# A change to a kernel

A Trainium2 kernel in raw Bass. Each change is traced through the code before it is run; then its result is given, and at the end why.

## The inputs

From the reference program:

~~~python
kernel_name = 'mk_flamingo_gated_d2_seqx_r8_8bfa4c'
~~~

The reference program's inputs, by name, type and shape:

~~~text
x: float32 [4, 256, 256]
ctx_512: float32 [4, 256, 64]
g_xattn: float32 [2]
g_ffn: float32 [2]
L0_xattn_W_k: float32 [64, 64]
L0_xattn_b_k: float32 [64]
L0_xattn_ln_gamma: float32 [256]
L0_xattn_ln_beta: float32 [256]
L0_ffn_gate_w: float32 [1024, 256]
L0_ffn_gate_b: float32 [1024]
L0_ffn_val_w: float32 [1024, 256]
L0_ffn_val_b: float32 [1024]
L0_ffn_out_w: float32 [256, 1024]
L0_ffn_out_b: float32 [256]
L1_xattn_Wq: float32 [2048, 256]
L1_xattn_w_kc_q: float32 [16, 128, 192]
L1_xattn_w_kc_kv: float32 [16, 128, 64]
L1_xattn_W_qr: float32 [16, 192, 64]
L1_xattn_W_kr: float32 [16, 64, 64]
L1_xattn_Wo: float32 [256, 2048]
L1_ffn_gating_w: float32 [256, 8]
L1_ffn_w1: float32 [8, 256, 1024]
L1_ffn_b1: float32 [8, 1024]
L1_ffn_w2: float32 [8, 1024, 256]
L1_ffn_b2: float32 [8, 256]
~~~

## The kernel

This version passes the check below. Parts that the changes do not touch are left out, as marked.

~~~python
from contextlib import ExitStack
import numpy as np
import concourse.bass as bass
from concourse import mybir
ALU = mybir.AluOpType
ACT = mybir.ActivationFunctionType
AX = mybir.AxisListType
F32 = mybir.dt.float32
F16 = mybir.dt.float16
BF16 = mybir.dt.bfloat16
U32 = mybir.dt.uint32
P = 128
B, S, D = 4, 256, 256
T = B * S
NT = T // P
TPB = S // P
KC = D // P
DC = 64
FH = 4 * D
NH, HK, DCQ = 16, 128, 192
HALF = DCQ // 2
G = 4
NG = NH // G
QT = G * HALF // P
NGB = B * NG
NHB = B * NH
NE, TOPK, EH = 8, 2, 1024
MH = EH // P
CAP = -(-T * TOPK * 5 // (NE * 4))
SLOTS = NE * CAP
WS = 64.0
MAGIC = 12582912.0
PASSES = ((0, 0), (0, 1), (1, 0))
def program(nc, A, out):
    ctx = ExitStack()
    with ctx:
        def sb(name, shape, dt=F32):
            return ctx.enter_context(nc.sbuf_tensor(name, shape, dt))
        def sem(name):
            return ctx.enter_context(nc.semaphore(name))
        def carve(arena, kb):
            at = [0]
            def take(shape, dt=F32):
                n = int(np.prod(shape)) * (4 if dt in (F32, U32) else 2) // 4
                a = arena[:, at[0]:at[0] + n]
                at[0] += n
                assert at[0] <= kb * 256, (at[0], kb)
                if dt != F32:
                    a = a.bitcast(dt)
                if len(shape) == 2:
                    a = a.rearrange("p (a b) -> p a b", a=shape[0])
                if len(shape) == 3:
                    a = a.rearrange("p (a b c) -> p a b c", a=shape[0], b=shape[1])
                return a
            return take
        bank = [ctx.enter_context(nc.psum_tensor(f"bank{i}", [P, 512], F32)) for i in range(8)]
        x_sb = sb("x_sb", [P, NT, D])
# ... lines 58 to 66 left out
        tgf = sb("tgf", [P, 2])
# ... lines 68 to 83 left out
        kvt = [lp([T], F16) for _ in range(2)]
        kvr = [lp([NT, DC], F16) for _ in range(2)]
        lw = sb("lw", [P, 34 * 256])
        se = sb("se", [P, 69 * 256])
# ... lines 88 to 158 left out
        s3 = carve(se, 69)
        eraw = s3([2, KC * EH])
        we = [[s3([2, KC * EH], F16) for _ in range(2)] for _ in range(2)]
        b2b = s3([NE, D])
        rows = s3([NT, 2 * D], F16)
        yt4 = s3([KC, S])
        got = eraw.rearrange("p a b -> p (a b)").rearrange("p (t k) -> p t k", t=NT)
        w3 = carve(lw, 34)
        slots = w3([3, 2 * D], F16)
        bufT = w3([2, KC * CAP], F16)
        hs = [w3([MH, CAP], F16) for _ in range(2)]
        hr = w3([2, CAP])
        oe = w3([6, D])
# ... lines 172 to 176 left out
        iota8 = sb("iota8", [P, NE])
        spare = sb("spare", [P, 1])
# ... lines 179 to 182 left out
        v8 = sb("v8", [P, NT, 8])
        i8 = sb("i8", [P, NT, 8], U32)
        idf = sb("idf", [P, NT, TOPK])
        oh = sb("oh", [P, NT, TOPK, NE])
        ohs = sb("ohs", [P, NT, NE], BF16)
        pr = sb("pr", [P, NT, TOPK, NE])
        pos = sb("pos", [P, NT, TOPK])
        val = sb("val", [P, NT, TOPK])
        base = sb("base", [P, NT, TOPK])
        sl = sb("sl", [P, NT, TOPK])
        sl2 = sb("sl2", [P, NT, TOPK])
        scat = sb("scat", [P, NT * TOPK], U32)
        gi = sb("gi", [P, NT, TOPK])
        gidx = sb("gidx", [P, NT * TOPK], U32)
        ws = sb("ws", [P, NT])
        wn = sb("wn", [P, NT, TOPK])
        zero = kvt[0][:, 0:2 * D]
        buf_d = nc.dram_tensor("dispatch", (SLOTS + P, 2 * D), F16).ap()
        oe_d = nc.dram_tensor("expert_rows", (SLOTS, D), F32).ap()
        x_v = A["x"].rearrange("b (h p) d -> p (b h) d", p=P)
        out_v = out.rearrange("b (h p) d -> p (b h) d", p=P)
        d_x, d_c, d_k, d_w, d_gb = sem("d_x"), sem("d_c"), sem("d_k"), sem("d_w"), sem("d_gb")
        d_n, d_m, d_z, d_t = sem("d_n"), sem("d_m"), sem("d_z"), sem("d_t")
        d_e, d_b, d_zero, d_scat, d_slot = sem("d_e"), sem("d_b"), sem("d_zero"), sem("d_scat"), sem("d_slot")
        d_oe, d_got, d_out = [sem(f"d_oe{i}") for i in range(6)], [sem(f"d_got{t}") for t in range(NT)], sem("d_out")
        c_dve, c_pool, c_act = sem("c_dve"), sem("c_pool"), sem("c_act")
        s_init = sem("s_init")
        s_stat, s_rstd, s_upd = sem("s_stat"), sem("s_rstd"), sem("s_upd")
# ... lines 211 to 225 left out
                                                     sem("a_at"), sem("v_at"), sem("p_cx"))
        v_norm, p_ct, a_ct, v_ct, p_out = sem("v_norm"), sem("p_ct"), sem("a_ct"), sem("v_ct"), sem("p_out")
        v_y3, g_row, p_yT3, a_yT3, p_lg = sem("v_y3"), sem("g_row"), sem("p_yT3"), sem("a_yT3"), sem("p_lg")
        v_el, a_el, v_oh, p_pos, v_idx, v_gidx = sem("v_el"), sem("a_el"), sem("v_oh"), sem("p_pos"), sem("v_idx"), sem("v_gidx")
        a_we, v_we = sem("a_we"), sem("v_we")
        p_bT, a_bT, v_bT = sem("p_bT"), sem("a_bT"), sem("v_bT")
        p_h, a_h, v_h, g_h, p_oe, v_oe = sem("p_h"), sem("a_h"), sem("v_h"), sem("g_h"), sem("p_oe"), sem("v_oe")
        v_fin = sem("v_fin")
        UD = 5 * FH // 8
        NCONST = 16 * 13
        NSET = NH // 2 + NH + 8
        KB = NH // 2 + NH
        def unit(u):
            w = KC * DCQ if u < NH else D
            bk, st = bank[4 + u % 4][:, 0:w], st_sb[:, u % 2, 0:w]
            if u >= NH:
                return bk, st, [n[:, u - NH, :] for n in nn]
            bk, st = [x.rearrange("p (a b c) -> p a b c", a=KC, b=2) for x in (bk, st)]
            return bk, st, [m[:, :, :, u * HALF:(u + 1) * HALF] for m in m1]
        def tiles_at(n):
            g, h = n // G, n % G
            return [c for c in {2: [QT * (g + 2)], 3: [QT * (g + 2) + 1, QT * (g + 2) + 2]}.get(h, []) if c < QT * NGB]
        def routed(n, at):
            return [n // NH - 1] if n >= NH and n % NH == at else []
        def pair_of(b):
            return slice(TPB * b, TPB * b + TPB)
        block = ctx.enter_context(nc.Block())
        @block.sync
        def _(sp):
            for h in range(2):
                sp.dma_start(x_sb[:, 4 * h:4 * h + 4, :], x_v[:, 4 * h:4 * h + 4, :]).then_inc(d_x, 16)
            sp.dma_start(wraw[0].rearrange("p (a b) -> p a b", a=KC),
                         A["gate_wT"].rearrange("(a p) n -> p a n", p=P)).then_inc(d_w, 16)
# ... lines 259 to 271 left out
            sp.wait_ge(a_abs, 3)
            sp.dma_start(zl, A["ZL"].rearrange("a k n -> k a n")).then_inc(d_z, 16)
            sp.dma_start(zr, A["ZR"].rearrange("a k n -> k a n")).then_inc(d_z, 16)
            sp.wait_ge(s_init, 5)
            for i in range(SLOTS // P):
                sp.dma_start(buf_d[i * P:(i + 1) * P, :], zero).then_inc(d_zero, 16)
            sp.wait_ge(p_set, KB)
            sp.dma_start(cosq, A["cosq"]).then_inc(d_t, 16)
            sp.dma_start(sinq, A["sinq"]).then_inc(d_t, 16)
            sp.wait_ge(p_set, NSET)
            sp.wait_ge(v_fo, NT)
            sp.dma_start(b2b, A["b2"].partition_broadcast(P)).then_inc(d_b, 16)
            def weights(e):
                if e >= 1:
                    sp.wait_ge(v_we, 4 * e)
                sp.dma_start(eraw[:, 0, :].rearrange("p (a b) -> p a b", a=KC),
                             A["w1"][e].rearrange("(a p) n -> p a n", p=P)).then_inc(d_e, 16)
                sp.dma_start(eraw[:, 1, :].rearrange("p (a b) -> p a b", a=MH),
                             A["w2"][e].rearrange("(a p) n -> p a n", p=P)).then_inc(d_e, 16)
            def dispatched(e):
                if e == 0:
                    sp.wait_ge(d_scat, 16 * NT * TOPK)
                else:
                    sp.wait_ge(p_bT, 2 * e)
                sp.dma_start(slots[:, 0:2, :], buf_d[e * CAP:e * CAP + 2 * P, :].rearrange("(a p) c -> p a c", p=P))\
                    .then_inc(d_slot, 16)
                sp.dma_start(slots[0:CAP - 2 * P, 2, :], buf_d[e * CAP + 2 * P:(e + 1) * CAP, :]).then_inc(d_slot, 16)
            weights(0)
            weights(1)
            dispatched(0)
            for e in range(NE):
                if e + 1 < NE:
                    dispatched(e + 1)
                if e + 2 < NE:
                    weights(e + 2)
                for i in range(3):
                    k = 3 * e + i
                    w = min(P, CAP - P * i)
                    sp.wait_ge(v_oe, k + 1)
                    sp.dma_start(oe_d[e * CAP + P * i:e * CAP + P * i + w, :], oe[0:w, k % 6, :])\
                        .then_inc(d_oe[k % 6], 16)
            for t in range(NT):
                sp.wait_ge(v_fin, t + 1)
                sp.dma_start(out_v[:, t, :], x_sb[:, t, :]).then_inc(d_out, 16)
            sp.wait_ge(d_out, 16 * NT)
        @block.gpsimd
        def _(pool):
            chain = [0]
            def link(ins):
                chain[0] += 1
                ins.then_inc(c_pool, 1)
                pool.wait_ge(c_pool, chain[0])
            nc.gpsimd.memset(onesf[:, :], 1.0).then_inc(s_init, 1)
            nc.gpsimd.memset(onesb[:, :], 1.0).then_inc(s_init, 1)
            nc.gpsimd.memset(zero, 0.0).then_inc(s_init, 1)
            nc.gpsimd.memset(mhalf[:, :], -0.5).then_inc(s_init, 1)
            nc.gpsimd.memset(magic[:, :], MAGIC).then_inc(s_init, 1)
            pool.wait_ge(s_init, 5)
            def inv_std(a, b, stat, src, ve, dst, eps):
                link(nc.gpsimd.tensor_scalar(ve[:, a:b], src[:, a:b, 1], eps, None, ALU.add))
                nc.gpsimd.tensor_tensor(dst[:, a:b], ve[:, a:b], mhalf[:, a:b], ALU.pow).then_inc(stat, 1)
            pool.wait_ge(s_stat, 1)
            inv_std(0, NT, s_rstd, mv, vareps, rstd, 1e-5)
            for s in range(B + 1):
                if s < B:
                    pool.wait_ge(v_sst, s + 1)
                    inv_std(TPB * s, TPB * s + TPB, g_srs, mv2, ve2, rstd2, 1e-6)
                if s >= 1:
                    b = s - 1
                    pool.wait_ge(v_z, b + 1)
                    if b == 0:
                        pool.wait_ge(d_k, 96)
                    zz = z_sb[:, TPB * b:TPB * b + TPB, :]
                    link(nc.gpsimd.tensor_tensor(zz, zz, gab.unsqueeze(1).broadcast_to([P, TPB, D]), ALU.mult))
                    nc.gpsimd.tensor_tensor(zz, zz, beb.unsqueeze(1).broadcast_to([P, TPB, D]), ALU.add)\
                        .then_inc(g_z, 1)
            def set_low(u):
                pool.wait_ge(a_set, u + 1)
                _, src, dst = unit(u)
                nc.gpsimd.tensor_tensor(dst[1], src, dst[0], ALU.subtract).then_inc(g_set, 1)
            for u in range(KB // 2):
                set_low(u)
            pool.wait_ge(s_stat, 2)
            inv_std(0, NT, s_rstd, mv, vareps, rstd, 1e-5)
            for u in range(KB // 2, KB):
                set_low(u)
            def rows_std(b):
                pool.wait_ge(s_stat, 3 + b)
                inv_std(TPB * b, TPB * b + TPB, s_rstd, mv, vareps, rstd, 1e-5)
# ... lines 361 to 369 left out
            def rotate(c):
                pool.wait_ge(a_raw, c + 1)
                if c >= 2:
                    pool.wait_ge(g_rope, c - 1)
                r = raw[:, c % 2, :].rearrange("p (h s) -> p h s", h=2)
                sn = sinq[:, c % QT, :].rearrange("p (h s) -> p h s", h=2)
                o = t2[:, c % 2, :].rearrange("p (h s) -> p h s", h=2)
                nc.gpsimd.tensor_tensor(o[:, 0, :], r[:, 1, :], sn[:, 0, :], ALU.mult).then_inc(g_t2, 1)
                nc.gpsimd.tensor_tensor(o[:, 1, :], r[:, 0, :], sn[:, 1, :], ALU.mult).then_inc(g_t2, 1)
                pool.wait_ge(g_t2, 2 * c + 2)
                pool.wait_ge(v_t1, c + 1)
                if c >= QT:
                    pool.wait_ge(p_qz, c // QT)
                nc.gpsimd.tensor_tensor(rope[:, c % QT, :], t1[:, c % 2, :], t2[:, c % 2, :], ALU.add)\
                    .then_inc(g_rope, 1)
            def route_std(b):
                pool.wait_ge(s_stat, 3 + B + b)
                inv_std(TPB * b, TPB * b + TPB, s_rstd, mv, vareps, rstd, 1e-5)
            def route_rows(b):
                for t in (TPB * b, TPB * b + 1):
                    pool.wait_ge(v_y3, t + 1)
                    link(nc.gpsimd.tensor_copy(rows[:, t, 0:D], y_sb[:, t, :]))
                    nc.gpsimd.tensor_tensor(rows[:, t, D:2 * D], y_sb[:, t, :], rows[:, t, 0:D], ALU.subtract)\
                        .then_inc(g_row, 1)
            def route_out(b):
                pool.wait_ge(v_idx, b + 1)
                pool.wait_ge(g_row, TPB * (b + 1))
                for i in range(TPB * TOPK * b, TPB * TOPK * (b + 1)):
                    nc.gpsimd.indirect_dma_start(
                        out=buf_d[:, :], out_offset=bass.IndirectOffsetOnAxis(ap=scat[:, i:i + 1], axis=0),
                        in_=rows[:, i // TOPK, :], in_offset=None).then_inc(d_scat, 16)
            for c in range(2 * QT):
                rotate(c)
            for n in range(NHB):
# ... lines 404 to 411 left out
            route_std(B - 1)
            route_rows(B - 1)
            route_out(B - 1)
            for e in range(NE):
                for m in range(MH):
                    n = e * MH + m
                    pool.wait_ge(v_h, n + 1)
                    nc.gpsimd.tensor_tensor(hs[1][:, m, :], hr[:, n % 2, :], hs[0][:, m, :], ALU.subtract)\
                        .then_inc(g_h, 1)
            pool.wait_ge(v_we, 4 * NE)
            pool.wait_ge(a_we, 4 * NE)
            for r in range(6):
                pool.wait_ge(d_oe[r], 16 * NE // 2)
            pool.wait_ge(v_gidx, B)
            for i in range(NT * TOPK):
                nc.gpsimd.indirect_dma_start(
                    out=got[:, i // TOPK, (i % TOPK) * D:(i % TOPK + 1) * D], out_offset=None,
                    in_=oe_d[:, :], in_offset=bass.IndirectOffsetOnAxis(ap=gidx[:, i:i + 1], axis=0))\
                    .then_inc(d_got[i // TOPK], 16)
        @block.scalar
        def _(act):
            A_ = nc.scalar.activation
# ... lines 434 to 438 left out
            act.dma_start(bkb, A["b_k"].partition_broadcast(P)).then_inc(d_k, 16)
            act.dma_start(identf[:, :], A["identf"]).then_inc(d_c, 16)
            act.dma_start(ident16[:, :], A["ident16"]).then_inc(d_c, 16)
            act.dma_start(identb[:, :], A["identb"]).then_inc(d_c, 16)
            act.dma_start(gx[:, :], A["g_xattn"].partition_broadcast(P)).then_inc(d_c, 16)
            act.dma_start(gf[:, :], A["g_ffn"].partition_broadcast(P)).then_inc(d_c, 16)
            act.dma_start(ctx_n[:, :, :], A["ctx"].rearrange("(t p) d -> p t d", p=P)).then_inc(d_c, 16)
            act.dma_start(kcos[:, :, :], A["kcos"]).then_inc(d_c, 16)
            act.dma_start(ksin[:, :, :], A["ksin"]).then_inc(d_c, 16)
            act.dma_start(b1s[:, :], A["b1T"]).then_inc(d_c, 16)
            act.dma_start(gwt[:, :, :], A["gating_w"].rearrange("(a p) n -> p a n", p=P)).then_inc(d_c, 16)
            act.dma_start(trib[:, :], A["trib"]).then_inc(d_c, 16)
            act.dma_start(iota8[:, :], A["iota8"]).then_inc(d_c, 16)
            act.dma_start(spare[:, :], A["spare"]).then_inc(d_c, 16)
            act.wait_ge(d_c, NCONST)
            act.wait_ge(s_init, 5)
            act.wait_ge(d_k, 16 * 6)
            A_(tgx[:, :], gx[:, :], ACT.Tanh).then_inc(s_tanh, 1)
            A_(tgf[:, :], gf[:, :], ACT.Tanh).then_inc(s_tanh, 1)
            for i in range(2):
                act.wait_ge(p_kvT, i + 1)
# ... lines 460 to 481 left out
            for u in range(KB):
# ... lines 483 to 486 left out
                A_(st, src, ACT.Copy, scale=WS).then_inc(a_raws, 1)
                A_(dst[0], src, ACT.Copy, scale=WS).then_inc(a_set, 1)
            def key_side(u):
                act.wait_ge(p_set, KB + u + 1)
                A_(zp[:, 4 * u:4 * u + 4, :], bank[7][:, :].rearrange("p (a b) -> p a b", a=4), ACT.Copy)\
                    .then_inc(a_set, 1)
# ... lines 493 to 508 left out
                    act.wait_ge(v_qs2, t + 1)
                    A_(v_sb[:, t % 2, :], v_sb[:, t % 2, :], ACT.Identity, bias=magic[:, :], scale=qs2[:, t:t + 1])\
                        .then_inc(a_rnd, 1)
            act.wait_ge(d_zero, 16 * (SLOTS // P))
            for b in range(B):
                act.wait_ge(p_yT2, b + 1)
                A_(yth[:, :, b * S:(b + 1) * S], bank[b % 2][:, :].rearrange("p (a b) -> p a b", a=KC), ACT.Copy)\
# ... lines 516 to 518 left out
            for i in range(2):
                act.wait_ge(p_kr, i + 1)
                A_(kvt[0][:, 512 * i:512 * i + 512], bank[2 + i][:, :], ACT.Copy).then_inc(a_kr, 1)
            def raw_copy(c):
                act.wait_ge(p_qb, c + 1)
                if c == 0:
                    act.wait_ge(v_krl, 1)
                if c >= 2:
                    act.wait_ge(g_t2, 2 * (c - 1))
                A_(raw[:, c % 2, :], bank[c % 2][:, :], ACT.Copy).then_inc(a_raw, 1)
            def qz_high(g):
                act.wait_ge(p_qz, g + 1)
                if g >= 2:
                    act.wait_ge(p_sc, G * (g - 1))
                A_(qz[0][:, g % 2, :], bank[2][:, :], ACT.Copy).then_inc(a_qz, 1)
# ... lines 534 to 543 left out
            def at_high(n):
                act.wait_ge(p_at, n + 1)
                if n >= 2:
                    act.wait_ge(p_cx, n - 1)
                A_(at[0][:, n % 2, :], bank[5][:, :], ACT.Copy).then_inc(a_at, 1)
            def ct_high(g):
                act.wait_ge(p_ct, g + 1)
                if g >= 1:
                    act.wait_ge(p_out, g)
                A_(ct[0], bank[2][:, :], ACT.Copy).then_inc(a_ct, 1)
            def split_high(k):
                e, q = k // 4, k % 4
                act.wait_ge(d_e, 32 * (e + 1))
                if e >= 2:
                    act.wait_ge(p_oe, 3 * (e - 1))
                A_(we[q // 2][0][:, e % 2, (q % 2) * EH:(q % 2 + 1) * EH],
                   eraw[:, q // 2, (q % 2) * EH:(q % 2 + 1) * EH], ACT.Copy, scale=WS).then_inc(a_we, 1)
            def route_turned(b):
                act.wait_ge(p_yT3, b + 1)
                if b >= 1:
                    act.wait_ge(p_lg, b)
                A_(yt4, bank[0][:, :].rearrange("p (a b) -> p a b", a=KC), ACT.Copy).then_inc(a_yT3, 1)
            def route_exp(b):
                act.wait_ge(v_el, b + 1)
                A_(el[:, pair_of(b), :], el[:, pair_of(b), :], ACT.Exp).then_inc(a_el, 1)
# ... lines 569 to 594 left out
            def rows_high(e):
                act.wait_ge(p_bT, 2 * e + 1)
                if e >= 1:
                    act.wait_ge(p_h, MH * e)
                A_(bufT[:, 0, :], bank[0][:, :].bitcast(F16)[:, 0:KC * CAP], ACT.Copy).then_inc(a_bT, 1)
# ... lines 600 to 612 left out
        def _(dve):
            V = nc.vector
            chain = [0]
            def link(ins):
                chain[0] += 1
                ins.then_inc(c_dve, 1)
                dve.wait_ge(c_dve, chain[0])
            def normed(t, sig):
                V.tensor_scalar(y_sb[:, t, :], x_sb[:, t, :], mv[:, t, 0:1], rstd[:, t:t + 1],
                                ALU.subtract, ALU.mult).then_inc(sig, 1)
            def all_stats(k):
                for t in range(NT):
                    ins = V.bn_stats(stats[:, t, :], x_sb[:, t, :])
                link(ins)
                for t in range(NT):
                    ins = V.bn_aggr(mv[:, t, :], stats[:, t, :])
                ins.then_inc(s_stat, 1)
                dve.wait_ge(s_rstd, k)
# ... lines 631 to 638 left out
            def ternary(i, dst):
                if i == 0:
                    dve.wait_ge(p_abs, 1)
                    link(V.tensor_scalar(gw[:, :], bank[3][:, 0:3], 1.0 / (FH * D), 1e-5, ALU.mult, ALU.max))
                    V.tensor_scalar(thr[:, :], gw[:, :], 0.5, None, ALU.mult)
                    link(V.tensor_scalar(nthr[:, :], gw[:, :], -0.5, None, ALU.mult))
                link(V.tensor_scalar(dst, wraw[i], nthr[:, i:i + 1], None, ALU.is_lt))
                V.scalar_tensor_tensor(dst, wraw[i], thr[:, i:i + 1], dst, ALU.is_gt, ALU.subtract)\
                    .then_inc(v_tern, 1)
# ... lines 648 to 712 left out
            def stats_of(b):
                for t in (TPB * b, TPB * b + 1):
                    ins = V.bn_stats(stats[:, t, :], x_sb[:, t, :])
                link(ins)
                for t in (TPB * b, TPB * b + 1):
                    ins = V.bn_aggr(mv[:, t, :], stats[:, t, :])
                ins.then_inc(s_stat, 1)
            def norm_rows(b):
                dve.wait_ge(s_rstd, 3 + b)
                for t in (TPB * b, TPB * b + 1):
                    normed(t, v_y2)
# ... lines 724 to 787 left out
            def turn(c):
                dve.wait_ge(a_raw, c + 1)
                if c >= 2:
                    dve.wait_ge(g_rope, c - 1)
                V.tensor_tensor(t1[:, c % 2, :], bank[c % 2][:, :], cosq[:, c % QT, :], ALU.mult).then_inc(v_t1, 1)
            def qz_low(g):
                dve.wait_ge(a_qz, g + 1)
                V.tensor_tensor(qz[1][:, g % 2, :], bank[2][:, :], qz[0][:, g % 2, :], ALU.subtract).then_inc(v_qz, 1)
            def maxima(n):
                dve.wait_ge(p_sc, n + 1)
                if n >= 2:
                    dve.wait_ge(a_exp, TPB * (n - 1))
                V.tensor_reduce(nmax[:, n % 2, :], bank[3 + n % 2][:, :].rearrange("p (a b) -> p a b", a=TPB),
                                AX.X, ALU.max, negate=True).then_inc(v_max, 1)
            def at_low(n):
                dve.wait_ge(a_at, n + 1)
                V.tensor_tensor(at[1][:, n % 2, :], bank[5][:, :], at[0][:, n % 2, :], ALU.subtract).then_inc(v_at, 1)
# ... lines 805 to 814 left out
            def ct_low(g):
                dve.wait_ge(a_ct, g + 1)
                V.tensor_tensor(ct[1], bank[2][:, :], ct[0], ALU.subtract).then_inc(v_ct, 1)
            def update(b):
                dve.wait_ge(p_out, NG * (b + 1))
                ts = slice(TPB * b, TPB * b + TPB)
                V.scalar_tensor_tensor(x_sb[:, ts, :], bank[7][:, :].rearrange("p (a b) -> p a b", a=TPB), tgx1[:, 0:1],
                                       x_sb[:, ts, :], ALU.mult, ALU.add).then_inc(s_upd, 1)
            def split_low(k):
                e, q = k // 4, k % 4
                part = slice((q % 2) * EH, (q % 2 + 1) * EH)
                dve.wait_ge(a_we, k + 1)
                V.scalar_tensor_tensor(we[q // 2][1][:, e % 2, part], eraw[:, q // 2, part], WS,
                                       we[q // 2][0][:, e % 2, part], ALU.mult, ALU.subtract).then_inc(v_we, 1)
            def route_stats(b):
                dve.wait_ge(s_upd, 2 * NT + b + 1)
                stats_of(b)
            def route_norm(b):
                dve.wait_ge(s_rstd, 3 + B + b)
                for t in (TPB * b, TPB * b + 1):
                    normed(t, v_y3)
            def route_logits(b):
                ts = pair_of(b)
                dve.wait_ge(p_lg, b + 1)
                lg = bank[0][:, 0:TPB * NE].rearrange("p (a b) -> p a b", a=TPB)
                link(V.tensor_reduce(mx[:, ts], lg, AX.X, ALU.max))
                V.tensor_tensor(el[:, ts, :], lg, mx[:, ts].unsqueeze(2).broadcast_to([P, TPB, NE]), ALU.subtract)\
                    .then_inc(v_el, 1)
            def route_pick(b):
                ts = pair_of(b)
                dve.wait_ge(a_el, b + 1)
                link(V.tensor_reduce(es[:, ts], el[:, ts, :], AX.X, ALU.add))
                link(V.reciprocal(es[:, ts], es[:, ts]))
# ... lines 848 to 858 left out
                                          idf[:, ts, k].unsqueeze(2).broadcast_to([P, TPB, NE]), ALU.is_equal)
                link(ins)
                V.tensor_tensor(ohs[:, ts, :], oh[:, ts, 0, :], oh[:, ts, 1, :], ALU.add).then_inc(v_oh, 1)
            def route_place(b):
                ts = pair_of(b)
                js = slice(TPB * TOPK * b, TPB * TOPK * (b + 1))
                dve.wait_ge(p_pos, b + 1)
                cnt = bank[0][:, 0:TPB * NE].rearrange("p (a b) -> p a b", a=TPB)
                for k in range(TOPK):
                    ins = V.tensor_tensor(pr[:, ts, k, :], cnt, oh[:, ts, k, :], ALU.mult)
                link(ins)
                link(V.tensor_reduce(pos[:, ts, :], pr[:, ts, :, :], AX.X, ALU.add))
                V.tensor_scalar(val[:, ts, :], pos[:, ts, :], float(CAP), None, ALU.is_lt)
                link(V.tensor_scalar(base[:, ts, :], idf[:, ts, :], float(CAP), None, ALU.mult))
                link(V.tensor_tensor(sl[:, ts, :], pos[:, ts, :], base[:, ts, :], ALU.add))
                link(V.scalar_tensor_tensor(sl2[:, ts, :], sl[:, ts, :], spare[:, 0:1], val[:, ts, :],
                                            ALU.subtract, ALU.mult))
                V.tensor_scalar(scat[:, js], sl2[:, ts, :].rearrange("p a b -> p (a b)"), spare[:, 0:1], None, ALU.add)\
                    .then_inc(v_idx, 1)
                link(V.scalar_tensor_tensor(gi[:, ts, :], pos[:, ts, :], float(CAP - 1), base[:, ts, :],
                                            ALU.min, ALU.add))
                V.tensor_copy(gidx[:, js], gi[:, ts, :].rearrange("p a b -> p (a b)")).then_inc(v_gidx, 1)
                link(V.tensor_tensor(ws[:, ts], v8[:, ts, 0], v8[:, ts, 1], ALU.add))
                link(V.tensor_scalar(ws[:, ts], ws[:, ts], 1e-8, None, ALU.add))
                link(V.reciprocal(ws[:, ts], ws[:, ts]))
                link(V.tensor_tensor(wn[:, ts, :], v8[:, ts, 0:TOPK], ws[:, ts].unsqueeze(2).broadcast_to([P, TPB, TOPK]),
                                     ALU.mult))
                link(V.tensor_tensor(wn[:, ts, :], wn[:, ts, :], val[:, ts, :], ALU.mult))
                link(V.tensor_scalar(wn[:, ts, :], wn[:, ts, :], tgf[:, 1:2], None, ALU.mult))
            for g in range(2):
                for c in range(QT * g, QT * g + QT):
                    turn(c)
# ... lines 891 to 931 left out
            def rows_low(e):
                dve.wait_ge(p_bT, 2 * e + 2)
                if e >= 1:
                    dve.wait_ge(p_h, MH * e)
                V.tensor_copy(bufT[:, 1, :], bank[1][:, :].bitcast(F16)[:, 0:KC * CAP]).then_inc(v_bT, 1)
            rows_low(0)
            for e in range(NE):
                for m in range(MH):
                    n = e * MH + m
                    dve.wait_ge(a_h, n + 1)
# ... lines 942 to 944 left out
                        .then_inc(v_h, 1)
                if e + 1 < NE:
                    rows_low(e + 1)
                    for q in range(4):
                        split_low(4 * (e + 1) + q)
                for i in range(3):
                    k = 3 * e + i
                    w = min(P, CAP - P * i)
                    dve.wait_ge(p_oe, k + 1)
                    if k >= 6:
                        dve.wait_ge(d_oe[k % 6], 16 * (k // 6))
                    V.scalar_tensor_tensor(oe[0:w, k % 6, :], bank[5 + i][0:w, 0:D], 1.0 / (WS * WS), b2b[0:w, e, :],
                                           ALU.mult, ALU.add).then_inc(v_oe, 1)
            for t in range(NT):
                dve.wait_ge(d_got[t], 16 * TOPK)
                link(V.scalar_tensor_tensor(x_sb[:, t, :], got[:, t, 0:D], wn[:, t, 0:1], x_sb[:, t, :],
                                            ALU.mult, ALU.add))
                V.scalar_tensor_tensor(x_sb[:, t, :], got[:, t, D:2 * D], wn[:, t, 1:2], x_sb[:, t, :],
                                       ALU.mult, ALU.add).then_inc(v_fin, 1)
        @block.tensor
        def _(pe):
            M = nc.tensor.matmul
            TR = nc.tensor.transpose
# ... lines 968 to 974 left out
            ins.then_inc(p_kv, 1)
            pe.wait_ge(d_c, NCONST)
            for s in range(B + 1):
                if s < B:
# ... lines 979 to 1004 left out
                        ins = M(bank[b % 2][:, it * S:(it + 1) * S], outT[0:DC, t * P:(t + 1) * P],
                                kvT0[0:DC, b * S:(b + 1) * S], start=True, stop=True)
                    ins.then_inc(p_sim, 1)
            pe.wait_ge(s_init, 5)
            pe.wait_ge(a_abs, 3)
            M(bank[3][:, 0:3], onesf[:, :], wabs[:, :], start=True, stop=True).then_inc(p_abs, 1)
            pe.wait_ge(a_oT, B)
# ... lines 1012 to 1028 left out
            def key_side(u):
                if u == 0:
                    pe.wait_ge(d_z, 32)
                pe.wait_ge(a_set, KB + u)
                for j in range(4):
                    k = 4 * u + j
                    ins = M(bank[7][:, j * P:(j + 1) * P], zl[:, k, :], zr[:, 2 * (k // 8) + j // 2, :],
                            start=True, stop=True)
                ins.then_inc(p_set, 1)
            def turn_q(t):
                pe.wait_ge(v_q, t + 1)
                if t >= 1:
                    pe.wait_ge(a_qT, t)
                for kc in range(KC):
                    ins = TR(bank[0][:, 0:P].bitcast(BF16)[:, kc * P:(kc + 1) * P], q_sb[:, t, kc * P:(kc + 1) * P],
                             identb[:, :])
                ins.then_inc(p_qT, 1)
# ... lines 1046 to 1146 left out
            def turn_scores(n):
                pe.wait_ge(a_exp, TPB * (n + 1))
                if n >= 1:
                    pe.wait_ge(v_at, n)
                for st in range(TPB):
                    for lt in range(TPB):
                        ins = TR(bank[5][:, lt * S + st * P:lt * S + (st + 1) * P],
                                 e_sb[:, n % 2, st * S + lt * P:st * S + (lt + 1) * P], identf[:, :])
                ins.then_inc(p_at, 1)
# ... lines 1156 to 1169 left out
            def turn_context(g):
                pe.wait_ge(v_norm, g + 1)
                pe.wait_ge(v_qz, min(g + 3, NGB))
                for st in range(TPB):
                    for pair in range(2):
                        ins = TR(bank[2][:, pair * S + st * P:pair * S + (st + 1) * P],
                                 cxn[:, st * S + pair * P:st * S + (pair + 1) * P], identf[:, :])
                ins.then_inc(p_ct, 1)
# ... lines 1178 to 1191 left out
            def route_turn(b):
                pe.wait_ge(v_y3, TPB * (b + 1))
                pe.wait_ge(v_t1, min(QT * (NG * (b + 1) + 3), QT * NGB))
                for it in range(TPB):
                    for kc in range(KC):
                        ins = TR(bank[0][:, kc * S + it * P:kc * S + (it + 1) * P],
                                 y_sb[:, TPB * b + it, kc * P:(kc + 1) * P], identf[:, :])
                ins.then_inc(p_yT3, 1)
            def route_logits(b):
                pe.wait_ge(a_yT3, b + 1)
                pe.wait_ge(v_t1, min(QT * (NG * (b + 1) + 4), QT * NGB))
                for t in range(TPB):
                    for kc in range(KC):
                        ins = M(bank[0][:, t * NE:(t + 1) * NE], yt4[:, kc, t * P:(t + 1) * P], gwt[:, kc, :],
                                start=(kc == 0), stop=(kc == KC - 1))
                ins.then_inc(p_lg, 1)
# ... lines 1208 to 1304 left out
def tables():
    def rot(length, dim):
        inv = (1.0 / np.float32(10000.0) ** (np.arange(0, dim, 2, dtype=np.float32) / np.float32(dim))).astype(np.float32)
        f = np.arange(length, dtype=np.float32)[:, None] * inv[None, :]
        return np.repeat(np.sin(f), 2, axis=-1), np.repeat(np.cos(f), 2, axis=-1)
# ... lines 1310 to 1316 left out
    ks = ks * np.where(np.arange(DC) < DC // 2, -1.0, 1.0).astype(np.float32)
    kcos, ksin = [t.reshape(TPB, P, DC).transpose(1, 0, 2).astype(np.float32) for t in (kc, ks)]
    eye = np.eye(P, dtype=np.float32)
    return {
        "cosq": cosq, "sinq": sinq, "kcos": kcos, "ksin": ksin, "identf": eye, "ident16": eye.astype(np.float16),
        "identb": eye.astype(mybir.dt.np(BF16)), "trib": np.triu(np.ones((P, P), np.float32), 1).astype(mybir.dt.np(BF16)),
        "spare": SLOTS + np.arange(P, dtype=np.float32).reshape(P, 1), "iota8": np.tile(np.arange(NE, dtype=np.float32), (P, 1)),
    }
def kernel(**inputs):
    import concourse.bacc as bacc
    from concourse.bass_utils import run_bass_kernel_spmd
    a = {k: np.asarray(v) for k, v in inputs.items()}
    zl = np.zeros((NG, 2, 4, 2, DC, P), np.float32)
    zr = np.zeros((NH // 2, 2, DC, 2, DC), np.float32)
    for g in range(NG):
        for half in range(2):
            for j in range(4):
                t, pair = (j + 1) // 2, j // 2
                for row in range(P):
                    h, i = divmod(t * P + row, HALF)
                    if h // 2 == pair:
                        zl[g, half, j, h % 2, :, row] = a["L1_xattn_W_qr"][G * g + h, half * HALF + i, :]
    for h in range(NH):
        zr[h // 2, h % 2, :, h % 2, :] = a["L1_xattn_W_kr"][h].T
    arrays = {
        "x": a["x"], "ctx": a["ctx_512"].reshape(T, DC), "ctxT": a["ctx_512"].reshape(T, DC).T,
        "g_xattn": a["g_xattn"], "g_ffn": a["g_ffn"],
        "W_kT": a["L0_xattn_W_k"].T, "b_k": a["L0_xattn_b_k"], "ln_gamma": a["L0_xattn_ln_gamma"],
        "ln_beta": a["L0_xattn_ln_beta"],
        "gate_wT": a["L0_ffn_gate_w"].T, "gate_b": a["L0_ffn_gate_b"], "val_wT": a["L0_ffn_val_w"].T,
        "val_b": a["L0_ffn_val_b"], "out_wT": a["L0_ffn_out_w"].T, "out_b": a["L0_ffn_out_b"],
        "Wq": a["L1_xattn_Wq"], "w_kc_q": a["L1_xattn_w_kc_q"], "w_kc_kv": a["L1_xattn_w_kc_kv"],
        "WoT": a["L1_xattn_Wo"].T, "ZL": zl.reshape(NG * 2 * 4, P, P), "ZR": zr.reshape(NH // 2, P, P),
        "gating_w": a["L1_ffn_gating_w"], "w1": a["L1_ffn_w1"], "w2": a["L1_ffn_w2"],
        "b1T": a["L1_ffn_b1"].reshape(NE * MH, P).T, "b2": a["L1_ffn_b2"],
        **tables(),
    }
    nc = bacc.Bacc("TRN2", target_bir_lowering=False, num_devices=1)
    feeds, aps = {}, {}
    for name, v in arrays.items():
        v = np.ascontiguousarray(v)
        feeds[f"in_{name}"] = v
        aps[name] = nc.dram_tensor(f"in_{name}", v.shape, mybir.dt.from_np(v.dtype), kind="ExternalInput").ap()
    out = nc.dram_tensor("out_x", (B, S, D), F32, kind="ExternalOutput").ap()
    program(nc, aps, out)
    r = run_bass_kernel_spmd(nc, [feeds], core_ids=[0])
    return r.results[0]["out_x"]
~~~

## The check

Each version is built for the chip and then run in the instruction-level simulator with its race detector on. The run must end, and the outputs must be finite and agree with the reference within bounds. A version can fail by a data race, a semaphore race, a deadlock, NaN or inf, wrong values, a read of memory that it has not written, or a refusal by the build. The simulator fills memory that was never written with NaN and refuses most reads of bytes that still belong to an earlier tile.

## Change 1, to the kernel above

~~~diff
--- before.py
+++ after.py
@@ -28,6 +28,7 @@
 MH = EH // P
 CAP = -(-T * TOPK * 5 // (NE * 4))
 SLOTS = NE * CAP
+RW = 2 * D + 2 * (1 + NE)
 WS = 64.0
 MAGIC = 12582912.0
 PASSES = ((0, 0), (0, 1), (1, 0))
@@ -160,11 +161,18 @@
         eraw = s3([2, KC * EH])
         we = [[s3([2, KC * EH], F16) for _ in range(2)] for _ in range(2)]
         b2b = s3([NE, D])
-        rows = s3([NT, 2 * D], F16)
+        rows_w = s3([NT * RW // 2])
+        rows = rows_w.bitcast(F16).rearrange("p (t c) -> p t c", t=NT)
+        rows_u = rows_w.bitcast(U32).rearrange("p (t c) -> p t c", t=NT)
+        rows_tok = rows_u[:, :, D]
+        rows_wt = rows_w.rearrange("p (t c) -> p t c", t=NT)[:, :, D + 1:D + 1 + NE]
         yt4 = s3([KC, S])
-        got = eraw.rearrange("p a b -> p (a b)").rearrange("p (t k) -> p t k", t=NT)
         w3 = carve(lw, 34)
-        slots = w3([3, 2 * D], F16)
+        slots_w = w3([3 * RW // 2])
+        slots = slots_w.bitcast(F16).rearrange("p (i c) -> p i c", i=3)
+        slots_u = slots_w.bitcast(U32).rearrange("p (i c) -> p i c", i=3)
+        slots_tok = slots_u[:, :, D]
+        slots_wt = slots_w.rearrange("p (i c) -> p i c", i=3)[:, :, D + 1:D + 1 + NE]
         bufT = w3([2, KC * CAP], F16)
         hs = [w3([MH, CAP], F16) for _ in range(2)]
         hr = w3([2, CAP])
@@ -192,19 +200,19 @@
         sl = sb("sl", [P, NT, TOPK])
         sl2 = sb("sl2", [P, NT, TOPK])
         scat = sb("scat", [P, NT * TOPK], U32)
-        gi = sb("gi", [P, NT, TOPK])
-        gidx = sb("gidx", [P, NT * TOPK], U32)
+        wsel = sb("wsel", [P, NT, TOPK, NE])
+        tokid = sb("tokid", [P, NT], U32)
+        wslot = sb("wslot", [P, NE, 3])
+        tslot = sb("tslot", [P, NE, 3], U32)
         ws = sb("ws", [P, NT])
         wn = sb("wn", [P, NT, TOPK])
-        zero = kvt[0][:, 0:2 * D]
-        buf_d = nc.dram_tensor("dispatch", (SLOTS + P, 2 * D), F16).ap()
-        oe_d = nc.dram_tensor("expert_rows", (SLOTS, D), F32).ap()
+        buf_d = nc.dram_tensor("dispatch", (SLOTS + P, RW // 2), U32).ap()
         x_v = A["x"].rearrange("b (h p) d -> p (b h) d", p=P)
-        out_v = out.rearrange("b (h p) d -> p (b h) d", p=P)
+        out_v = out[0:T, :].rearrange("(t p) d -> p t d", p=P)
         d_x, d_c, d_k, d_w, d_gb = sem("d_x"), sem("d_c"), sem("d_k"), sem("d_w"), sem("d_gb")
         d_n, d_m, d_z, d_t = sem("d_n"), sem("d_m"), sem("d_z"), sem("d_t")
         d_e, d_b, d_zero, d_scat, d_slot = sem("d_e"), sem("d_b"), sem("d_zero"), sem("d_scat"), sem("d_slot")
-        d_oe, d_got, d_out = [sem(f"d_oe{i}") for i in range(6)], [sem(f"d_got{t}") for t in range(NT)], sem("d_out")
+        d_add, d_out = [sem(f"d_add{i}") for i in range(6)], sem("d_out")
         c_dve, c_pool, c_act = sem("c_dve"), sem("c_pool"), sem("c_act")
         s_init = sem("s_init")
         s_stat, s_rstd, s_upd = sem("s_stat"), sem("s_rstd"), sem("s_upd")
@@ -226,13 +234,12 @@
                                                      sem("a_at"), sem("v_at"), sem("p_cx"))
         v_norm, p_ct, a_ct, v_ct, p_out = sem("v_norm"), sem("p_ct"), sem("a_ct"), sem("v_ct"), sem("p_out")
         v_y3, g_row, p_yT3, a_yT3, p_lg = sem("v_y3"), sem("g_row"), sem("p_yT3"), sem("a_yT3"), sem("p_lg")
-        v_el, a_el, v_oh, p_pos, v_idx, v_gidx = sem("v_el"), sem("a_el"), sem("v_oh"), sem("p_pos"), sem("v_idx"), sem("v_gidx")
+        v_el, a_el, v_oh, p_pos, v_idx, v_meta = sem("v_el"), sem("a_el"), sem("v_oh"), sem("p_pos"), sem("v_idx"), sem("v_meta")
         a_we, v_we = sem("a_we"), sem("v_we")
         p_bT, a_bT, v_bT = sem("p_bT"), sem("a_bT"), sem("v_bT")
         p_h, a_h, v_h, g_h, p_oe, v_oe = sem("p_h"), sem("a_h"), sem("v_h"), sem("g_h"), sem("p_oe"), sem("v_oe")
-        v_fin = sem("v_fin")
         UD = 5 * FH // 8
-        NCONST = 16 * 13
+        NCONST = 16 * 14
         NSET = NH // 2 + NH + 8
         KB = NH // 2 + NH
         def unit(u):
@@ -272,9 +279,8 @@
             sp.wait_ge(a_abs, 3)
             sp.dma_start(zl, A["ZL"].rearrange("a k n -> k a n")).then_inc(d_z, 16)
             sp.dma_start(zr, A["ZR"].rearrange("a k n -> k a n")).then_inc(d_z, 16)
-            sp.wait_ge(s_init, 5)
-            for i in range(SLOTS // P):
-                sp.dma_start(buf_d[i * P:(i + 1) * P, :], zero).then_inc(d_zero, 16)
+            for i in range(SLOTS // (2 * CAP)):
+                sp.dma_start(buf_d[2 * CAP * i:2 * CAP * (i + 1), :], A["empty"]).then_inc(d_zero, 16)
             sp.wait_ge(p_set, KB)
             sp.dma_start(cosq, A["cosq"]).then_inc(d_t, 16)
             sp.dma_start(sinq, A["sinq"]).then_inc(d_t, 16)
@@ -293,27 +299,25 @@
                     sp.wait_ge(d_scat, 16 * NT * TOPK)
                 else:
                     sp.wait_ge(p_bT, 2 * e)
-                sp.dma_start(slots[:, 0:2, :], buf_d[e * CAP:e * CAP + 2 * P, :].rearrange("(a p) c -> p a c", p=P))\
+                    sp.wait_ge(v_meta, e)
+                sp.dma_start(slots_u[:, 0:2, :], buf_d[e * CAP:e * CAP + 2 * P, :].rearrange("(a p) c -> p a c", p=P))\
                     .then_inc(d_slot, 16)
-                sp.dma_start(slots[0:CAP - 2 * P, 2, :], buf_d[e * CAP + 2 * P:(e + 1) * CAP, :]).then_inc(d_slot, 16)
+                sp.dma_start(slots_u[0:CAP - 2 * P, 2, :], buf_d[e * CAP + 2 * P:(e + 1) * CAP, :]).then_inc(d_slot, 16)
             weights(0)
             weights(1)
-            dispatched(0)
+            for b in range(B):
+                sp.wait_ge(s_upd, 2 * NT + b + 1)
+                if b == B - 1:
+                    dispatched(0)
+                sp.dma_start(out_v[:, pair_of(b), :], x_sb[:, pair_of(b), :]).then_inc(d_out, 16)
             for e in range(NE):
                 if e + 1 < NE:
                     dispatched(e + 1)
                 if e + 2 < NE:
                     weights(e + 2)
-                for i in range(3):
-                    k = 3 * e + i
-                    w = min(P, CAP - P * i)
-                    sp.wait_ge(v_oe, k + 1)
-                    sp.dma_start(oe_d[e * CAP + P * i:e * CAP + P * i + w, :], oe[0:w, k % 6, :])\
-                        .then_inc(d_oe[k % 6], 16)
-            for t in range(NT):
-                sp.wait_ge(v_fin, t + 1)
-                sp.dma_start(out_v[:, t, :], x_sb[:, t, :]).then_inc(d_out, 16)
-            sp.wait_ge(d_out, 16 * NT)
+            sp.wait_ge(d_out, 16 * B)
+            for r in range(6):
+                sp.wait_ge(d_add[r], 16 * NE // 2)
         @block.gpsimd
         def _(pool):
             chain = [0]
@@ -323,10 +327,9 @@
                 pool.wait_ge(c_pool, chain[0])
             nc.gpsimd.memset(onesf[:, :], 1.0).then_inc(s_init, 1)
             nc.gpsimd.memset(onesb[:, :], 1.0).then_inc(s_init, 1)
-            nc.gpsimd.memset(zero, 0.0).then_inc(s_init, 1)
             nc.gpsimd.memset(mhalf[:, :], -0.5).then_inc(s_init, 1)
             nc.gpsimd.memset(magic[:, :], MAGIC).then_inc(s_init, 1)
-            pool.wait_ge(s_init, 5)
+            pool.wait_ge(s_init, 4)
             def inv_std(a, b, stat, src, ve, dst, eps):
                 link(nc.gpsimd.tensor_scalar(ve[:, a:b], src[:, a:b, 1], eps, None, ALU.add))
                 nc.gpsimd.tensor_tensor(dst[:, a:b], ve[:, a:b], mhalf[:, a:b], ALU.pow).then_inc(stat, 1)
@@ -394,10 +397,12 @@
             def route_out(b):
                 pool.wait_ge(v_idx, b + 1)
                 pool.wait_ge(g_row, TPB * (b + 1))
+                if b == 0:
+                    pool.wait_ge(d_zero, 16 * (SLOTS // (2 * CAP)))
                 for i in range(TPB * TOPK * b, TPB * TOPK * (b + 1)):
                     nc.gpsimd.indirect_dma_start(
                         out=buf_d[:, :], out_offset=bass.IndirectOffsetOnAxis(ap=scat[:, i:i + 1], axis=0),
-                        in_=rows[:, i // TOPK, :], in_offset=None).then_inc(d_scat, 16)
+                        in_=rows_u[:, i // TOPK, :], in_offset=None).then_inc(d_scat, 16)
             for c in range(2 * QT):
                 rotate(c)
             for n in range(NHB):
@@ -412,22 +417,28 @@
             route_std(B - 1)
             route_rows(B - 1)
             route_out(B - 1)
+            def add_rows(e, i):
+                k = 3 * e + i
+                w = min(P, CAP - P * i)
+                pool.wait_ge(v_oe, k + 1)
+                if k == 0:
+                    pool.wait_ge(d_out, 16 * B)
+                if i == 0 and e >= 1:
+                    for r in range(3):
+                        pool.wait_ge(d_add[(3 * (e - 1) + r) % 6], 16 * ((e - 1) // 2 + 1))
+                nc.gpsimd.indirect_dma_start(
+                    out=out[:, :], out_offset=bass.IndirectOffsetOnAxis(ap=tslot[0:w, e, i:i + 1], axis=0),
+                    in_=oe[0:w, k % 6, :], in_offset=None, compute_op=ALU.add).then_inc(d_add[k % 6], 16)
             for e in range(NE):
                 for m in range(MH):
                     n = e * MH + m
                     pool.wait_ge(v_h, n + 1)
                     nc.gpsimd.tensor_tensor(hs[1][:, m, :], hr[:, n % 2, :], hs[0][:, m, :], ALU.subtract)\
                         .then_inc(g_h, 1)
-            pool.wait_ge(v_we, 4 * NE)
-            pool.wait_ge(a_we, 4 * NE)
-            for r in range(6):
-                pool.wait_ge(d_oe[r], 16 * NE // 2)
-            pool.wait_ge(v_gidx, B)
-            for i in range(NT * TOPK):
-                nc.gpsimd.indirect_dma_start(
-                    out=got[:, i // TOPK, (i % TOPK) * D:(i % TOPK + 1) * D], out_offset=None,
-                    in_=oe_d[:, :], in_offset=bass.IndirectOffsetOnAxis(ap=gidx[:, i:i + 1], axis=0))\
-                    .then_inc(d_got[i // TOPK], 16)
+                    if e >= 1 and m in (2, 4, 6):
+                        add_rows(e - 1, m // 2 - 1)
+            for i in range(3):
+                add_rows(NE - 1, i)
         @block.scalar
         def _(act):
             A_ = nc.scalar.activation
@@ -450,8 +461,9 @@
             act.dma_start(trib[:, :], A["trib"]).then_inc(d_c, 16)
             act.dma_start(iota8[:, :], A["iota8"]).then_inc(d_c, 16)
             act.dma_start(spare[:, :], A["spare"]).then_inc(d_c, 16)
+            act.dma_start(tokid[:, :], A["tokid"]).then_inc(d_c, 16)
             act.wait_ge(d_c, NCONST)
-            act.wait_ge(s_init, 5)
+            act.wait_ge(s_init, 4)
             act.wait_ge(d_k, 16 * 6)
             A_(tgx[:, :], gx[:, :], ACT.Tanh).then_inc(s_tanh, 1)
             A_(tgf[:, :], gf[:, :], ACT.Tanh).then_inc(s_tanh, 1)
@@ -509,7 +521,6 @@
                     act.wait_ge(v_qs2, t + 1)
                     A_(v_sb[:, t % 2, :], v_sb[:, t % 2, :], ACT.Identity, bias=magic[:, :], scale=qs2[:, t:t + 1])\
                         .then_inc(a_rnd, 1)
-            act.wait_ge(d_zero, 16 * (SLOTS // P))
             for b in range(B):
                 act.wait_ge(p_yT2, b + 1)
                 A_(yth[:, :, b * S:(b + 1) * S], bank[b % 2][:, :].rearrange("p (a b) -> p a b", a=KC), ACT.Copy)\
@@ -859,6 +870,18 @@
                                           idf[:, ts, k].unsqueeze(2).broadcast_to([P, TPB, NE]), ALU.is_equal)
                 link(ins)
                 V.tensor_tensor(ohs[:, ts, :], oh[:, ts, 0, :], oh[:, ts, 1, :], ALU.add).then_inc(v_oh, 1)
+                link(V.tensor_tensor(ws[:, ts], v8[:, ts, 0], v8[:, ts, 1], ALU.add))
+                link(V.tensor_scalar(ws[:, ts], ws[:, ts], 1e-8, None, ALU.add))
+                link(V.reciprocal(ws[:, ts], ws[:, ts]))
+                link(V.tensor_scalar(ws[:, ts], ws[:, ts], tgf[:, 1:2], None, ALU.mult))
+                link(V.tensor_tensor(wn[:, ts, :], v8[:, ts, 0:TOPK], ws[:, ts].unsqueeze(2).broadcast_to([P, TPB, TOPK]),
+                                     ALU.mult))
+                for k in range(TOPK):
+                    ins = V.tensor_tensor(wsel[:, ts, k, :], oh[:, ts, k, :],
+                                          wn[:, ts, k].unsqueeze(2).broadcast_to([P, TPB, NE]), ALU.mult)
+                link(ins)
+                V.tensor_copy(rows_tok[:, ts], tokid[:, ts])
+                link(V.tensor_tensor(rows_wt[:, ts, :], wsel[:, ts, 0, :], wsel[:, ts, 1, :], ALU.add))
             def route_place(b):
                 ts = pair_of(b)
                 js = slice(TPB * TOPK * b, TPB * TOPK * (b + 1))
@@ -875,16 +898,6 @@
                                             ALU.subtract, ALU.mult))
                 V.tensor_scalar(scat[:, js], sl2[:, ts, :].rearrange("p a b -> p (a b)"), spare[:, 0:1], None, ALU.add)\
                     .then_inc(v_idx, 1)
-                link(V.scalar_tensor_tensor(gi[:, ts, :], pos[:, ts, :], float(CAP - 1), base[:, ts, :],
-                                            ALU.min, ALU.add))
-                V.tensor_copy(gidx[:, js], gi[:, ts, :].rearrange("p a b -> p (a b)")).then_inc(v_gidx, 1)
-                link(V.tensor_tensor(ws[:, ts], v8[:, ts, 0], v8[:, ts, 1], ALU.add))
-                link(V.tensor_scalar(ws[:, ts], ws[:, ts], 1e-8, None, ALU.add))
-                link(V.reciprocal(ws[:, ts], ws[:, ts]))
-                link(V.tensor_tensor(wn[:, ts, :], v8[:, ts, 0:TOPK], ws[:, ts].unsqueeze(2).broadcast_to([P, TPB, TOPK]),
-                                     ALU.mult))
-                link(V.tensor_tensor(wn[:, ts, :], wn[:, ts, :], val[:, ts, :], ALU.mult))
-                link(V.tensor_scalar(wn[:, ts, :], wn[:, ts, :], tgf[:, 1:2], None, ALU.mult))
             for g in range(2):
                 for c in range(QT * g, QT * g + QT):
                     turn(c)
@@ -934,7 +947,15 @@
                 if e >= 1:
                     dve.wait_ge(p_h, MH * e)
                 V.tensor_copy(bufT[:, 1, :], bank[1][:, :].bitcast(F16)[:, 0:KC * CAP]).then_inc(v_bT, 1)
+            def slot_meta(e):
+                w = CAP - 2 * P
+                dve.wait_ge(d_slot, 32 * (e + 1))
+                V.tensor_copy(wslot[:, e, 0:2], slots_wt[:, 0:2, e])
+                V.tensor_copy(wslot[0:w, e, 2:3], slots_wt[0:w, 2:3, e])
+                V.tensor_copy(tslot[:, e, 0:2], slots_tok[:, 0:2])
+                V.tensor_copy(tslot[0:w, e, 2:3], slots_tok[0:w, 2:3]).then_inc(v_meta, 1)
             rows_low(0)
+            slot_meta(0)
             for e in range(NE):
                 for m in range(MH):
                     n = e * MH + m
@@ -945,6 +966,7 @@
                         .then_inc(v_h, 1)
                 if e + 1 < NE:
                     rows_low(e + 1)
+                    slot_meta(e + 1)
                     for q in range(4):
                         split_low(4 * (e + 1) + q)
                 for i in range(3):
@@ -952,15 +974,11 @@
                     w = min(P, CAP - P * i)
                     dve.wait_ge(p_oe, k + 1)
                     if k >= 6:
-                        dve.wait_ge(d_oe[k % 6], 16 * (k // 6))
-                    V.scalar_tensor_tensor(oe[0:w, k % 6, :], bank[5 + i][0:w, 0:D], 1.0 / (WS * WS), b2b[0:w, e, :],
-                                           ALU.mult, ALU.add).then_inc(v_oe, 1)
-            for t in range(NT):
-                dve.wait_ge(d_got[t], 16 * TOPK)
-                link(V.scalar_tensor_tensor(x_sb[:, t, :], got[:, t, 0:D], wn[:, t, 0:1], x_sb[:, t, :],
-                                            ALU.mult, ALU.add))
-                V.scalar_tensor_tensor(x_sb[:, t, :], got[:, t, D:2 * D], wn[:, t, 1:2], x_sb[:, t, :],
-                                       ALU.mult, ALU.add).then_inc(v_fin, 1)
+                        dve.wait_ge(d_add[k % 6], 16 * (k // 6))
+                    link(V.scalar_tensor_tensor(oe[0:w, k % 6, :], bank[5 + i][0:w, 0:D], 1.0 / (WS * WS), b2b[0:w, e, :],
+                                                ALU.mult, ALU.add))
+                    V.tensor_scalar(oe[0:w, k % 6, :], oe[0:w, k % 6, :], wslot[0:w, e, i:i + 1], None, ALU.mult)\
+                        .then_inc(v_oe, 1)
         @block.tensor
         def _(pe):
             M = nc.tensor.matmul
@@ -1005,7 +1023,7 @@
                         ins = M(bank[b % 2][:, it * S:(it + 1) * S], outT[0:DC, t * P:(t + 1) * P],
                                 kvT0[0:DC, b * S:(b + 1) * S], start=True, stop=True)
                     ins.then_inc(p_sim, 1)
-            pe.wait_ge(s_init, 5)
+            pe.wait_ge(s_init, 4)
             pe.wait_ge(a_abs, 3)
             M(bank[3][:, 0:3], onesf[:, :], wabs[:, :], start=True, stop=True).then_inc(p_abs, 1)
             pe.wait_ge(a_oT, B)
@@ -1317,10 +1335,13 @@
     ks = ks * np.where(np.arange(DC) < DC // 2, -1.0, 1.0).astype(np.float32)
     kcos, ksin = [t.reshape(TPB, P, DC).transpose(1, 0, 2).astype(np.float32) for t in (kc, ks)]
     eye = np.eye(P, dtype=np.float32)
+    empty = np.zeros((2 * CAP, RW // 2), np.uint32)
+    empty[:, D] = T + np.arange(2 * CAP) % CAP
     return {
         "cosq": cosq, "sinq": sinq, "kcos": kcos, "ksin": ksin, "identf": eye, "ident16": eye.astype(np.float16),
         "identb": eye.astype(mybir.dt.np(BF16)), "trib": np.triu(np.ones((P, P), np.float32), 1).astype(mybir.dt.np(BF16)),
-        "spare": SLOTS + np.arange(P, dtype=np.float32).reshape(P, 1), "iota8": np.tile(np.arange(NE, dtype=np.float32), (P, 1)),
+        "spare": SLOTS + np.arange(P, dtype=np.float32).reshape(P, 1), "tokid": np.arange(T, dtype=np.uint32).reshape(NT, P).T, "empty": empty,
+        "iota8": np.tile(np.arange(NE, dtype=np.float32), (P, 1)),
     }
 def kernel(**inputs):
     import concourse.bacc as bacc
@@ -1357,7 +1378,7 @@
         v = np.ascontiguousarray(v)
         feeds[f"in_{name}"] = v
         aps[name] = nc.dram_tensor(f"in_{name}", v.shape, mybir.dt.from_np(v.dtype), kind="ExternalInput").ap()
-    out = nc.dram_tensor("out_x", (B, S, D), F32, kind="ExternalOutput").ap()
+    out = nc.dram_tensor("out_x", (T + CAP, D), F32, kind="ExternalOutput").ap()
     program(nc, aps, out)
     r = run_bass_kernel_spmd(nc, [feeds], core_ids=[0])
-    return r.results[0]["out_x"]
+    return r.results[0]["out_x"][:T].reshape(B, S, D)
~~~

### Trace

1. Hunks in order.
- `RW = 2*D + 2*(1+NE)` is added, which is 530 F16, or 265 words.
- `rows` and `slots` become views of `rows_w` and `slots_w`, with a token word at 256 and weight words at 257..264. `got` goes.
- `gi`, `gidx`, `zero`, `oe_d` go. `wsel`, `tokid`, `wslot`, `tslot` come. `buf_d` becomes U32, and `out` gets T+CAP rows.
- Semaphores: `d_oe`, `d_got`, `v_gidx`, `v_fin` go. `d_add[6]`, `v_meta` come. `NCONST` counts 14.
- SP: `buf_d` is filled from `A["empty"]`. `dispatched` waits `v_meta`. `out` is seeded from `x_sb`.
- Pool: one memset fewer, `s_init` 4, a `d_zero` wait, `add_rows`.
- ACT: a `tokid` load, and the `d_zero` wait is removed.
- DVE: weights move to `route_pick`, plus `slot_meta` and a scaling of `oe`. The final combine goes.
- PE: `s_init` 4. Host: `empty`, `tokid`, slicing of the result.

2. Space. CAP = 10240/32 = 320 and SLOTS = 2560. The `s3` arena holds 4096 + 8192 + 2048 + 8·265 (2120) + 512 = 16968 words of 17664. The printed `w3` parts are 795 + 640 + 2560 + 640 + 1536 = 6171 of 8704. Separate tensors grow by 512+32+96+96-128 = 608 bytes. `yt4` moves 72 words up. What other phases keep there is in omitted declarations, so the alias is not decided by print.

3. Views. 3·530//2 = 795 words; bitcast to F16 gives 1590, split by 3 gives 530. The row pitch of 1060 bytes is 4-byte aligned. `rows_wt` covers 257..264, ending exactly at 265. `rows[:, t, 0:2*D]` covers words 0..255, disjoint from the token word. The Pool row writes and the DVE metadata writes interleave in bytes but never share one.

4. Constants. The visible `d_c` loads are identf, ident16, identb, gx, gf, ctx, kcos, ksin, b1s, gwt, trib, iota8, spare: 13. `tokid` makes 14, matching `NCONST = 16 * 14`. No wait of DVE's own on these constants is printed. `tokid[p,t] = 128t+p` agrees with `x_v` and with `out_v`'s "(t p) d -> p t d".

5. `s_init`. Four memsets remain, and Pool, ACT and PE wait for 4. The SP wait vanished because SP no longer reads `zero`. ACT's `d_zero` wait protected `kvt[0]` while it was the DMA source; the source is now DRAM, so nothing remains to protect in `kvt[0]`. The fill is 2560//640 = 4 DMAs, `d_zero` = 64, and `pool.wait_ge(d_zero, 16 * (SLOTS // (2 * CAP)))` comes before the first scatter. Filler versus scatter is ordered. SP issues the fills before any wait on routing, so no cycle.

6. Does the scatter see its metadata? `V.tensor_copy(rows_tok...)` and the linked `rows_wt` add run in `route_pick`. `v_idx` is incremented later in `route_place`, after many `link` waits on the same engine. Pool waits `v_idx`, so the bytes have landed. Tokens reach 1343, and the Trainium skill's vector engine page says integers are exact below 2^24. Source and destination rows are both 265 U32, so no cast.

7. Values. For token t the word 257+e holds the k-th weight where `oh` selects e. `wn = v8/(sum+1e-8)·tgf`, as before. The removed `val` factor dropped overflow tokens; those go to rows SLOTS+p, which `dispatched` never reads (its last row is 2559). The `oe` result, bias included, is multiplied by `wslot`, equal to the old combine on top of the seeded `x_sb`.

8. `slots` reuse. Could SP overwrite `slots` before `slot_meta` reads? `dispatched(e)` waits `p_bT` 2e and `v_meta` e. e=0: `slot_meta(0)` waits `d_slot` 32, then `v_meta` 1, then `dispatched(1)`. Middle e=4: `d_slot` 160 can only come from five loads, since the sixth waits `v_meta` 5. Last e=7: `d_slot` 256. No later load can fill an earlier count. The last copy carries the increment and VectorE is strict FIFO. Partitions 64..127 of the third block are not loaded, and `slots_wt[0:w, 2:3, e]` with w=64 avoids them.

9. Cycle test on SP, DVE, Pool. SP at e=0: `dispatched(1)` needs `v_meta` 1, done before the DVE loop. `weights(2)` needs `v_we` 8, from the `split_low` that follows `slot_meta(1)`, whose load is already issued. Pool at e=1, m=2: `add_rows(0,0)` needs `v_oe` 1; `v_h` 11 already came after all three `v_oe` of expert 0 in DVE order. DVE at k=6 needs `d_add[0]` 16, from Pool at e=1, m=2. DVE at k=9 needs `d_add[3]` 16, issued at Pool e=2. At k=23 it needs `d_add[5]` 48 from k=17 (e=5), issued at Pool e=6. No cycle is visible. The final SP wait 16·4 matches 24 DMAs over six semaphores.

10. Seed before accumulation. SP copies pairs after `s_upd` 2·NT+b+1, the same count `route_stats` uses. `x_sb` has no writer after that. At k=0 Pool waits `d_out` 64, the full sum of four copies. The b=3 copy sits behind `dispatched(0)`, whose `d_scat` 256 depends only on routing. Closed.

11. Accumulates. The skill's DMA page warns that duplicate indices within one DMA lose addends, and that overlapping accumulates lose writes unless the earlier semaphore is waited for. Within an expert each token appears once (two distinct top experts), and an empty slot r carries T+r, from `T + np.arange(2*CAP) % CAP`. All 320 destinations are unique across the three DMAs. Between experts: e=1 waits `d_add[0..2]` 16; e=2 waits `d_add[3..5]` 16; e=3 waits `d_add[0..2]` 32; e=7 waits 64 on 0..2. These are complete sums for each. Within an expert the three run together on disjoint rows; the passing kernel already runs 16 indirect scatters on `buf_d[:, :]` together, though those do not accumulate. Indices reach 1343 of 1344 rows. Accumulation is issued from Pool, which the skill requires.

12. Rows T..T+CAP-1 of `out`: who writes them first? The seed covers `out[0:T, :]` only. An empty slot reads such a row, adds 0·value and writes it back. Mean load is 256 of 320 slots, so these rows are certainly touched. If the output tensor begins as NaN, they stay NaN; the host returns `[:T]`, so no returned element is affected. Whether a DMA accumulate onto an unwritten output row is itself refused, or counted as NaN on the way, cannot be derived from print. This stays open and is the main risk.

13. Scaling of `oe`. The first write is linked before the in-place `tensor_scalar`. `wslot` column e was written in `slot_meta(e)`, several instructions and waits earlier. `.then_inc(v_oe, 1)` sits on the second write, so neither the DMA nor the PE bank release comes early. Reuse of `oe` waits the accumulate's full count.

14. Weighing. Counts, layout, values and waits close. The riskiest new access is the accumulate into `out`: its real rows close with `pool.wait_ge(d_out, 16 * B)` and the per-expert `d_add` waits. The filler rows are uninitialised but sliced off. A pass is the likelier forecast, with an unwritten-row or NaN complaint as the alternative.

Verdict before the run: it passes the check (chance of passing: 64 in 100).

### Result

The version passed the check. It also gave the right result on a Trainium2 chip.

## Why change 1 passed

A near version produced NaN or inf:

~~~text
NonfiniteError: se has 6 nan elements, 0.00884433962264151%
~~~

From that version to this one (the hunks that bear on the fault; one other is left out):

~~~diff
--- before.py
+++ after.py
@@ -164,5 +164,6 @@
         rows_w = s3([NT * RW // 2])
         rows = rows_w.bitcast(F16).rearrange("p (t c) -> p t c", t=NT)
-        rows_tok = rows_w.bitcast(U32).rearrange("p (t c) -> p t c", t=NT)[:, :, D]
+        rows_u = rows_w.bitcast(U32).rearrange("p (t c) -> p t c", t=NT)
+        rows_tok = rows_u[:, :, D]
         rows_wt = rows_w.rearrange("p (t c) -> p t c", t=NT)[:, :, D + 1:D + 1 + NE]
         yt4 = s3([KC, S])
@@ -170,5 +171,6 @@
         slots_w = w3([3 * RW // 2])
         slots = slots_w.bitcast(F16).rearrange("p (i c) -> p i c", i=3)
-        slots_tok = slots_w.bitcast(U32).rearrange("p (i c) -> p i c", i=3)[:, :, D]
+        slots_u = slots_w.bitcast(U32).rearrange("p (i c) -> p i c", i=3)
+        slots_tok = slots_u[:, :, D]
         slots_wt = slots_w.rearrange("p (i c) -> p i c", i=3)[:, :, D + 1:D + 1 + NE]
         bufT = w3([2, KC * CAP], F16)
@@ -205,5 +207,5 @@
         ws = sb("ws", [P, NT])
         wn = sb("wn", [P, NT, TOPK])
-        buf_d = nc.dram_tensor("dispatch", (SLOTS + P, RW), F16).ap()
+        buf_d = nc.dram_tensor("dispatch", (SLOTS + P, RW // 2), U32).ap()
         x_v = A["x"].rearrange("b (h p) d -> p (b h) d", p=P)
         out_v = out[0:T, :].rearrange("(t p) d -> p t d", p=P)
@@ -299,7 +301,7 @@
                     sp.wait_ge(p_bT, 2 * e)
                     sp.wait_ge(v_meta, e)
-                sp.dma_start(slots[:, 0:2, :], buf_d[e * CAP:e * CAP + 2 * P, :].rearrange("(a p) c -> p a c", p=P))\
+                sp.dma_start(slots_u[:, 0:2, :], buf_d[e * CAP:e * CAP + 2 * P, :].rearrange("(a p) c -> p a c", p=P))\
                     .then_inc(d_slot, 16)
-                sp.dma_start(slots[0:CAP - 2 * P, 2, :], buf_d[e * CAP + 2 * P:(e + 1) * CAP, :]).then_inc(d_slot, 16)
+                sp.dma_start(slots_u[0:CAP - 2 * P, 2, :], buf_d[e * CAP + 2 * P:(e + 1) * CAP, :]).then_inc(d_slot, 16)
             weights(0)
             weights(1)
@@ -401,5 +403,5 @@
                     nc.gpsimd.indirect_dma_start(
                         out=buf_d[:, :], out_offset=bass.IndirectOffsetOnAxis(ap=scat[:, i:i + 1], axis=0),
-                        in_=rows[:, i // TOPK, :], in_offset=None).then_inc(d_scat, 16)
+                        in_=rows_u[:, i // TOPK, :], in_offset=None).then_inc(d_scat, 16)
             for c in range(2 * QT):
                 rotate(c)
~~~

The place that could most easily break is the 265-word row, which mixes F16 data, a token word and fp32 weights. Its DMAs carry it as U32: `in_=rows_u[:, i // TOPK, :]` into a U32 `buf_d`, then back into `slots_u`. An integer word has no NaN pattern, while compute still reads weights through the fp32 view `slots_wt`.

The near version passed `in_=rows[:, i // TOPK, :]`, an F16 view. Its message fits that scatter: 6 elements at 0.00884433962264151% make 67840, which is 128 × 530, one F16 row per partition, and `rows` lies in `se`. The message does not name the instruction, so the scatter is the likely reader. Each nonzero fp32 weight has a low half of nearly arbitrary bits; exponent bits all ones turn up about once in 32. With about 256 such halves, roughly 8 are expected, near the 6 reported. Token words up to 1023 are not NaN in F16.

The deciding rule, that an operand is tested for NaN in the dtype of the view through which it is read, even when only moved, is not stated by the message; it is inferred from the element count and from the pass once the same bytes are read through U32 views.

The accumulate holds by `pool.wait_ge(d_out, 16 * B)`, the per-expert `d_add` waits, and unique rows: an empty slot r targets T + r.

The trace in hindsight. Steps 10 and 11 decided the ordering. The gap is in steps 3 and 6: they checked pitch, overlap and "so no cast", but never asked what the metadata halves look like in the dtype the DMA declares, which is what the near version broke. The result settles step 12's doubt: accumulating onto the unseeded rows from T on is neither refused nor counted as a failure here. Step 2's arena alias and step 4's unseen DVE wait rested on left-out lines; the pass shows no fault from them.

To carry over. When fp32 or integer metadata is packed into a half-precision row, check the dtype that each DMA operand declares over the metadata; in this checker an F16 view can report NaN where a U32 view of the same bytes cannot.
